# Splitting the streamed weight pieces into high and low parts ahead of the matmuls that use them

A Trainium2 kernel in raw Bass, reviewed for correctness before it was run.

## The reference

~~~python
import numpy as np
import jax
import jax.numpy as jnp
def _softmax(x, axis=-1):
    return jax.nn.softmax(x, axis=axis)
def _gelu(x):
    return jax.nn.gelu(x, approximate=True)
def _silu(x):
    return jax.nn.silu(x)
def _sigmoid(x):
    return jax.nn.sigmoid(x)
def _layernorm(x, axis=-1, eps=1e-05):
    m = jnp.mean(x, axis=axis, keepdims=True)
    v = jnp.var(x, axis=axis, keepdims=True)
    return (x - m) / jnp.sqrt(v + eps)
def _scatter_add(tgt, idx, src, axis=0):
    return tgt.at[idx].add(src)
def _segment_sum(src, seg, n):
    return jax.ops.segment_sum(src, seg, n)
kernel_name = 'mk_gnn_ffn_d1_gnn_r8_c8ba6a'
def setup_inputs(seed: int=0):
    np.random.seed(seed)
    _w = jnp.asarray
    def _rec_inputs():
        import jax
        import jax.numpy as jnp
        _gk = jax.random.key(seed)
        x = -0.0005963 + 1.001 * jax.random.normal(jax.random.fold_in(_gk, 1), (384, 1024), jnp.float32)
        src = jax.random.randint(jax.random.fold_in(_gk, 2), (6144,), 0, 384, jnp.int32)
        dst = jax.random.randint(jax.random.fold_in(_gk, 3), (6144,), 0, 384, jnp.int32)
        _o = jnp.argsort(dst, stable=True)
        src = src[_o]
        dst = dst[_o]
        edge_type_5 = jax.random.randint(jax.random.fold_in(_gk, 12), (6144,), 0, 5, jnp.int32)
        return (x, src, dst, edge_type_5)
    x, src, dst, edge_type_5 = _rec_inputs()
    def _L0_gnn_setup():
        import jax, jax.numpy as jnp
        import numpy as np
        N = 384
        E = 12288
        IN_F = 1024
        OUT_F = 1024
        H = 16
        D = OUT_F // H
        NUM_ETYPES = 4
        def _build_mask(edge_index, edge_type, edge_type_weights, dtype):
            src, dst = (edge_index[0], edge_index[1])
            w = jax.nn.softplus(edge_type_weights)
            mask = jnp.full((N, N), -jnp.inf, dtype=dtype)
            mask = mask.at[src, dst].set(w[edge_type - 1])
            diag = jnp.diagonal(mask)
            idx = jnp.arange(N)
            mask = mask.at[idx, idx].set(jnp.where(jnp.isneginf(diag), w[3], diag))
            return mask
        key = jax.random.key(seed)
        ks = jax.random.split(key, 20)
        p = lambda k, shape: jax.random.normal(k, shape, dtype=jnp.float32) * 0.02
        return {'x': jax.random.normal(ks[0], (N, IN_F), dtype=jnp.float32), 'edge_index': jax.random.randint(ks[1], (2, E), 0, N), 'edge_type': jax.random.randint(ks[2], (E,), 1, NUM_ETYPES + 1), 'edge_type_weights': jnp.ones((NUM_ETYPES,), jnp.float32) + 0.1 * jax.random.normal(ks[3], (NUM_ETYPES,), dtype=jnp.float32), 'wq': p(ks[4], (OUT_F, IN_F)), 'bq': p(ks[5], (OUT_F,)), 'wk': p(ks[6], (OUT_F, IN_F)), 'bk': p(ks[7], (OUT_F,)), 'wv': p(ks[8], (OUT_F, IN_F)), 'bv': p(ks[9], (OUT_F,)), 'wiq': p(ks[10], (OUT_F, OUT_F)), 'biq': p(ks[11], (OUT_F,)), 'wik': p(ks[12], (OUT_F, OUT_F)), 'bik': p(ks[13], (OUT_F,)), 'wiv': p(ks[14], (OUT_F, OUT_F)), 'biv': p(ks[15], (OUT_F,)), 'wo': p(ks[16], (OUT_F, OUT_F)), 'bo': p(ks[17], (OUT_F,))}
    _L0_gnn_all = _L0_gnn_setup()
    _L0_gnn_in = {k: v for k, v in _L0_gnn_all.items() if k in ('edge_type_weights', 'wq', 'bq', 'wk', 'bk', 'wv', 'bv', 'wiq', 'biq', 'wik', 'bik', 'wiv', 'biv', 'wo', 'bo')}
    del _L0_gnn_all
    def _L0_ffn_setup():
        import jax, jax.numpy as jnp
        import numpy as np
        B, S, D = (1, 256, 1024)
        E, F = (16, 1024)
        NG, TKG, K = (4, 2, 4)
        NSH = 2
        SCALE = 2.5
        STD = 0.02
        EPG = E // NG
        def _route(x_flat, router_w, bias):
            logits = x_flat.astype(jnp.float32) @ router_w.T
            scores = jax.nn.sigmoid(logits)
            s = scores + bias[None, :]
            sg = s.reshape(-1, NG, EPG)
            group_score = jax.lax.top_k(sg, 2)[0].sum(-1)
            gidx = jax.lax.top_k(group_score, TKG)[1]
            gmask = jnp.sum(jax.nn.one_hot(gidx, NG, dtype=jnp.float32), axis=1) > 0
            emask = jnp.repeat(gmask, EPG, axis=1)
            masked = jnp.where(emask, s, -1.0)
            topk_idx = jax.lax.top_k(masked, K)[1]
            tw = jnp.take_along_axis(scores, topk_idx, axis=1)
            tw = tw / (tw.sum(-1, keepdims=True) + 1e-20)
            tw = tw * SCALE
            return (topk_idx, tw)
        key = jax.random.key(seed)
        ks = jax.random.split(key, 8)
        return {'hidden_states': jax.random.normal(ks[0], (B, S, D), jnp.float32), 'router_w': jax.random.normal(ks[1], (E, D), jnp.float32) * STD, 'bias': jnp.zeros((E,), jnp.float32), 'gate_w': jax.random.normal(ks[2], (E, D, F), jnp.float32) * STD, 'up_w': jax.random.normal(ks[3], (E, D, F), jnp.float32) * STD, 'down_w': jax.random.normal(ks[4], (E, F, D), jnp.float32) * STD, 'sh_gate_w': jax.random.normal(ks[5], (D, NSH * F), jnp.float32) * STD, 'sh_up_w': jax.random.normal(ks[6], (D, NSH * F), jnp.float32) * STD, 'sh_down_w': jax.random.normal(ks[7], (NSH * F, D), jnp.float32) * STD}
    _L0_ffn_all = _L0_ffn_setup()
    _L0_ffn_in = {k: v for k, v in _L0_ffn_all.items() if k in ('router_w', 'bias', 'gate_w', 'up_w', 'down_w', 'sh_gate_w', 'sh_up_w', 'sh_down_w')}
    del _L0_ffn_all
    return {'x': x, 'src': src, 'dst': dst, 'edge_type_5': edge_type_5, 'L0_gnn_edge_type_weights': _L0_gnn_in['edge_type_weights'], 'L0_gnn_wq': _L0_gnn_in['wq'], 'L0_gnn_bq': _L0_gnn_in['bq'], 'L0_gnn_wk': _L0_gnn_in['wk'], 'L0_gnn_bk': _L0_gnn_in['bk'], 'L0_gnn_wv': _L0_gnn_in['wv'], 'L0_gnn_bv': _L0_gnn_in['bv'], 'L0_gnn_wiq': _L0_gnn_in['wiq'], 'L0_gnn_biq': _L0_gnn_in['biq'], 'L0_gnn_wik': _L0_gnn_in['wik'], 'L0_gnn_bik': _L0_gnn_in['bik'], 'L0_gnn_wiv': _L0_gnn_in['wiv'], 'L0_gnn_biv': _L0_gnn_in['biv'], 'L0_gnn_wo': _L0_gnn_in['wo'], 'L0_gnn_bo': _L0_gnn_in['bo'], 'L0_ffn_router_w': _L0_ffn_in['router_w'], 'L0_ffn_bias': _L0_ffn_in['bias'], 'L0_ffn_gate_w': _L0_ffn_in['gate_w'], 'L0_ffn_up_w': _L0_ffn_in['up_w'], 'L0_ffn_down_w': _L0_ffn_in['down_w'], 'L0_ffn_sh_gate_w': _L0_ffn_in['sh_gate_w'], 'L0_ffn_sh_up_w': _L0_ffn_in['sh_up_w'], 'L0_ffn_sh_down_w': _L0_ffn_in['sh_down_w']}
def reference(x, src, dst, edge_type_5, L0_gnn_edge_type_weights, L0_gnn_wq, L0_gnn_bq, L0_gnn_wk, L0_gnn_bk, L0_gnn_wv, L0_gnn_bv, L0_gnn_wiq, L0_gnn_biq, L0_gnn_wik, L0_gnn_bik, L0_gnn_wiv, L0_gnn_biv, L0_gnn_wo, L0_gnn_bo, L0_ffn_router_w, L0_ffn_bias, L0_ffn_gate_w, L0_ffn_up_w, L0_ffn_down_w, L0_ffn_sh_gate_w, L0_ffn_sh_up_w, L0_ffn_sh_down_w):
    import jax
    import jax.numpy as jnp
    def _L0_gnn_ref(x, edge_index, edge_type, edge_type_weights, wq, bq, wk, bk, wv, bv, wiq, biq, wik, bik, wiv, biv, wo, bo):
        import jax, jax.numpy as jnp
        import numpy as np
        N = 384
        E = 12288
        IN_F = 1024
        OUT_F = 1024
        H = 16
        D = OUT_F // H
        NUM_ETYPES = 4
        def _build_mask(edge_index, edge_type, edge_type_weights, dtype):
            src, dst = (edge_index[0], edge_index[1])
            w = jax.nn.softplus(edge_type_weights)
            mask = jnp.full((N, N), -jnp.inf, dtype=dtype)
            mask = mask.at[src, dst].set(w[edge_type - 1])
            diag = jnp.diagonal(mask)
            idx = jnp.arange(N)
            mask = mask.at[idx, idx].set(jnp.where(jnp.isneginf(diag), w[3], diag))
            return mask
        q = x @ wq.T + bq
        k = x @ wk.T + bk
        v = x @ wv.T + bv
        q2 = (q @ wiq.T + biq).reshape(N, H, D).transpose(1, 0, 2)
        k2 = (k @ wik.T + bik).reshape(N, H, D).transpose(1, 0, 2)
        v2 = (v @ wiv.T + biv).reshape(N, H, D).transpose(1, 0, 2)
        mask = _build_mask(edge_index, edge_type, edge_type_weights, x.dtype)
        scale = 1.0 / np.sqrt(D).astype(np.float32)
        scores = jnp.einsum('hnd,hmd->hnm', q2, k2) * scale + mask[None]
        attn = jax.nn.softmax(scores, axis=-1)
        out = jnp.einsum('hnm,hmd->hnd', attn, v2)
        out = out.transpose(1, 0, 2).reshape(N, OUT_F)
        return out @ wo.T + bo
    def _L0_ffn_ref(hidden_states, router_w, bias, gate_w, up_w, down_w, sh_gate_w, sh_up_w, sh_down_w):
        import jax, jax.numpy as jnp
        import numpy as np
        B, S, D = (1, 256, 1024)
        E, F = (16, 1024)
        NG, TKG, K = (4, 2, 4)
        NSH = 2
        SCALE = 2.5
        STD = 0.02
        EPG = E // NG
        def _route(x_flat, router_w, bias):
            logits = x_flat.astype(jnp.float32) @ router_w.T
            scores = jax.nn.sigmoid(logits)
            s = scores + bias[None, :]
            sg = s.reshape(-1, NG, EPG)
            group_score = jax.lax.top_k(sg, 2)[0].sum(-1)
            gidx = jax.lax.top_k(group_score, TKG)[1]
            gmask = jnp.sum(jax.nn.one_hot(gidx, NG, dtype=jnp.float32), axis=1) > 0
            emask = jnp.repeat(gmask, EPG, axis=1)
            masked = jnp.where(emask, s, -1.0)
            topk_idx = jax.lax.top_k(masked, K)[1]
            tw = jnp.take_along_axis(scores, topk_idx, axis=1)
            tw = tw / (tw.sum(-1, keepdims=True) + 1e-20)
            tw = tw * SCALE
            return (topk_idx, tw)
        x = hidden_states.reshape(-1, D)
        topk_idx, tw = _route(x, router_w, bias)
        combine = (jax.nn.one_hot(topk_idx, E, dtype=tw.dtype) * tw[..., None]).sum(1)
        h = jnp.einsum('td,edf->etf', x, gate_w)
        u = jnp.einsum('td,edf->etf', x, up_w)
        y = jnp.einsum('etf,efd->etd', jax.nn.silu(h) * u, down_w)
        routed = jnp.einsum('etd,te->td', y, combine)
        sh = jax.nn.silu(x @ sh_gate_w) * (x @ sh_up_w) @ sh_down_w
        return (routed + sh).reshape(hidden_states.shape)
    edge_index = jnp.stack([src, dst])
    x = x + _L0_gnn_ref(_layernorm(x, axis=-1), edge_index, edge_type_5, L0_gnn_edge_type_weights, L0_gnn_wq, L0_gnn_bq, L0_gnn_wk, L0_gnn_bk, L0_gnn_wv, L0_gnn_bv, L0_gnn_wiq, L0_gnn_biq, L0_gnn_wik, L0_gnn_bik, L0_gnn_wiv, L0_gnn_biv, L0_gnn_wo, L0_gnn_bo)
    x = x + _L0_ffn_ref(_layernorm(x, axis=-1)[None], L0_ffn_router_w, L0_ffn_bias, L0_ffn_gate_w, L0_ffn_up_w, L0_ffn_down_w, L0_ffn_sh_gate_w, L0_ffn_sh_up_w, L0_ffn_sh_down_w)[0]
    return x
_drawn_inputs = setup_inputs
def setup_inputs(seed=0):
    import zlib
    import numpy as np
    out = dict(_drawn_inputs(seed))
    spreads = {'L0_ffn_bias': (0.0, 0.1)}
    factors = {'L0_gnn_edge_type_weights': 3.87,
     'L0_gnn_wq': 2.988,
     'L0_gnn_bq': 8.0,
     'L0_gnn_wk': 2.908,
     'L0_gnn_bk': 8.0,
     'L0_gnn_bv': 3.981,
     'L0_gnn_wiq': 3.44,
     'L0_gnn_biq': 8.0,
     'L0_gnn_wik': 3.354,
     'L0_gnn_bik': 8.0}
    for name, (base, spread) in spreads.items():
        noise = np.random.default_rng([zlib.crc32(name.encode()), seed]).standard_normal(out[name].shape)
        drawn = base * np.exp(spread * noise) if base else spread * noise
        out[name] = jnp.asarray(drawn.astype(out[name].dtype))
    for name, factor in factors.items():
        out[name] = (out[name] * factor).astype(out[name].dtype)
    return out
~~~

## The kernel before

This version passed the check below.

~~~python
from contextlib import ExitStack
import numpy as np
import concourse.bass as bass
from concourse import mybir
from concourse.alu_op_type import AluOpType as ALU
F32 = mybir.dt.float32
F32R = mybir.dt.float32r
BF16 = mybir.dt.bfloat16
I32 = mybir.dt.int32
ACT = mybir.ActivationFunctionType
AX = mybir.AxisListType
P = 128
N = 384
NT = N // P
D = 1024
KT = D // P
HEADS = 16
DH = D // HEADS
EDGES = 6144
EC = EDGES // P
SUPER = 8
NS = EC // SUPER
EXPERTS = 16
GROUPS = 4
GSIZE = EXPERTS // GROUPS
SHARED = 2
ROUTE_SCALE = 2.5
EPS = 1e-5
ABSENT = -1.0e30
HALF = 512
KPIECE = 4
RAW = 4
SPLIT = 3
class Lane:
    def __init__(self, sem):
        self.sem, self.count, self.steps, self.waited = sem, 0, [], {}
    def wait(self, *tokens):
        for sem, value in tokens:
            if self.waited.get(id(sem), 0) < value:
                self.waited[id(sem)] = value
                self.steps.append(lambda e, s=sem, v=value: e.wait_ge(s, v))
    def run(self, step):
        self.steps.append(step)
    def do(self, step):
        self.count += 1
        self.steps.append(lambda e: step(e).then_inc(self.sem, 1))
        return self.sem, self.count
    def chain(self, step):
        done = self.do(step)
        self.wait(done)
        return done
    def emit(self, engine):
        for step in self.steps:
            step(engine)
class Arrival:
    def __init__(self, sem):
        self.sem, self.count = sem, 0
    def load(self, lane, out, in_):
        self.count += 16
        lane.run(lambda e: e.dma_start(out, in_).then_inc(self.sem, 16))
        return self.sem, self.count
def build(nc, A, out):
    with ExitStack() as ctx, ExitStack() as gnn_buffers:
        def sb(name, shape, dt=F32, scope=ctx):
            return scope.enter_context(nc.sbuf_tensor(name, shape, dt))
        def sem(name):
            return ctx.enter_context(nc.semaphore(name))
        bank = [ctx.enter_context(nc.psum_tensor(f"bank{i}", [P, HALF], F32)) for i in range(8)]
        bank_read = [None] * 8
        raw = sb("raw", [P, RAW, KPIECE, HALF])
        w_hi = sb("w_hi", [P, SPLIT, KPIECE, HALF], F32R)
        w_lo = sb("w_lo", [P, SPLIT, KPIECE, HALF], F32R)
        in_hi = sb("in_hi", [P, KT, N], F32R)
        in_lo = sb("in_lo", [P, KT, N], F32R)
        x_rows = sb("x_rows", [P, NT, D])
        ident = sb("ident", [P, P])
        stats = sb("stats", [P, NT, 2, 6])
        meanvar = sb("meanvar", [P, NT, 2])
        rstd = sb("rstd", [P, NT])
        half_neg = sb("half_neg", [P, NT])
        row_bias = sb("row_bias", [P, D])
        cols = sb("cols", [P, 5, KT])
        g = gnn_buffers
        mid_hi = sb("mid_hi", [P, KT, N], F32R, g)
        mid_lo = sb("mid_lo", [P, KT, N], F32R, g)
        q2 = sb("q2", [P, KT, N], F32, g)
        rows = q2[:].rearrange("p k n -> p (k n)").rearrange("p (t d) -> p t d", t=NT)
        k2 = sb("k2", [P, KT, N], F32, g)
        mask8 = sb("mask8", [P, NT, N], F32, g)
        sums = sb("sums", [P, 4, 2], F32, g)
        etw = sb("etw", [P, 6, 4], F32, g)
        with ExitStack() as edge_buffers:
            b = edge_buffers
            src_row = sb("src_row", [P, SUPER * P], I32, b)
            dst_row = sb("dst_row", [P, SUPER * P], I32, b)
            key_row = sb("key_row", [P, SUPER * P], F32, b)
            later = sb("later", [P, SUPER * P], BF16, b)
            same = sb("same", [P, SUPER * P], BF16, b)
            onehot_src = sb("onehot_src", [P, 2, N], BF16, b)
            onehot_dst = sb("onehot_dst", [P, 2, N], BF16, b)
            node = sb("node", [P, N], F32, b)
            diag = sb("diag", [P, NT, N], F32, b)
            ecol_i = sb("ecol_i", [P, 3, EC], I32, b)
            ecol = sb("ecol", [P, 8, EC], F32, b)
        with ExitStack() as attention_buffers:
            b = attention_buffers
            v2 = sb("v2", [P, NT, D], F32, b)
            score = sb("score", [P, 2, N], F32, b)
            prob = sb("prob", [P, 3, N], F32, b)
            prob_t = sb("prob_t", [P, 2, NT, N], F32, b)
        gnn_buffers.close()
        act_hi = sb("act_hi", [P, KT, N], F32R)
        act_lo = sb("act_lo", [P, KT, N], F32R)
        rows2 = sb("rows2", [P, NT, D])
        gated = sb("gated", [P, NT, HALF])
        hidden = sb("hidden", [P, 2, HALF])
        router_raw = sb("router_raw", [P, KT, EXPERTS])
        router_hi = sb("router_hi", [P, KT, EXPERTS], F32R)
        router_lo = sb("router_lo", [P, KT, EXPERTS], F32R)
        e_bias = sb("e_bias", [P, EXPERTS])
        prob_e = sb("prob_e", [P, NT, EXPERTS])
        r = [sb(f"route{i}", [P, NT, EXPERTS]) for i in range(4)]
        gs = sb("gs", [P, NT, 6, GROUPS])
        beats = sb("beats", [P, EXPERTS, EXPERTS])
        beats2 = sb("beats2", [P, EXPERTS, EXPERTS])
        earlier = sb("earlier", [P, EXPERTS, EXPERTS])
        combine = sb("combine", [P, NT, EXPERTS])
        denom = sb("denom", [P, NT])
        pe, act, dve, pool = (Lane(sem(f"{n}_done")) for n in ("tensor", "scalar", "vector", "gpsimd"))
        sync = Lane(None)
        raw_in = [Arrival(sem(f"raw_in{i}")) for i in range(RAW)]
        pieces = []
        raw_free = [None] * RAW
        split_free = [None] * SPLIT
        def matrix(w, halves=(0, 1)):
            return [w.rearrange("(k p) f -> p k f", p=P)[:, kh * KPIECE:(kh + 1) * KPIECE,
                                                         c * HALF:(c + 1) * HALF]
                    for c in halves for kh in range(KT // KPIECE)]
        for w in ("wq", "wiq", "wk", "wik", "wv", "wiv", "wo"):
            pieces += matrix(A[w])
        def unit_matrices(u):
            if u < SHARED:
                cut = slice(u * D, (u + 1) * D)
                return A["sh_gate"][:, cut], A["sh_up"][:, cut], A["sh_down"][cut, :]
            return A["gate"][u - SHARED], A["up"][u - SHARED], A["down"][u - SHARED]
        UNITS = SHARED + EXPERTS
        for u in range(UNITS):
            gate, up, down = unit_matrices(u)
            for c in range(2):
                pieces += matrix(gate, (c,)) + matrix(up, (c,))
            pieces += matrix(down)
        loaded, taken = [], [0]
        def load_ahead(upto):
            while len(loaded) < min(upto, len(pieces)):
                i = len(loaded)
                s = i % RAW
                if raw_free[s]:
                    sync.wait(raw_free[s])
                loaded.append(raw_in[s].load(sync, raw[:, s], pieces[i]))
        def next_piece():
            i = taken[0]
            taken[0] += 1
            load_ahead(i + 1)
            s, t = i % RAW, i % SPLIT
            act.wait(loaded[i])
            if split_free[t]:
                act.wait(split_free[t])
            hi = act.do(lambda e: e.activation(w_hi[:, t], raw[:, s], ACT.Copy))
            dve.wait(hi)
            lo = dve.do(lambda e: e.tensor_tensor(w_lo[:, t], raw[:, s], w_hi[:, t].bitcast(F32),
                                                  ALU.subtract))
            raw_free[s] = lo
            load_ahead(i + 1 + RAW)
            return t, (hi, lo)
        def piece_done(t, done):
            split_free[t] = done
        PASSES = ((0, 0), (1, 0), (0, 1))
        def product_rows(source, evacuate, banks, tiles=range(NT), behind=()):
            for kh in range(KT // KPIECE):
                t, ready = next_piece()
                pe.wait(*ready)
                for i in tiles:
                    bk = banks[i]
                    if kh == 0 and bank_read[bk]:
                        pe.wait(bank_read[bk])
                    for n in range(KPIECE):
                        k = kh * KPIECE + n
                        for m, (a, w) in enumerate(PASSES):
                            first, last = k == 0 and m == 0, k == KT - 1 and m == 2
                            step = (lambda e, bk=bk, k=k, i=i, a=a, w=w, n=n, t=t, first=first, last=last:
                                    e.matmul(bank[bk][:], source[a][:, k, i * P:(i + 1) * P],
                                             (w_hi, w_lo)[w][:, t, n], start=first, stop=last))
                            if n == KPIECE - 1 and m == 2:
                                done = pe.do(step)
                            else:
                                pe.run(step)
                    if kh == KT // KPIECE - 1:
                        bank_read[bk] = evacuate(i, bk, done)
                piece_done(t, done)
                if kh == 0:
                    for work in behind:
                        work()
        turn = [0]
        def product_cols(source, c, evacuate):
            ring = (3, 4, 5, 6, 7)
            banks = [ring[(turn[0] + m) % 5] for m in range(4)]
            turn[0] += 4
            for kh in range(KT // KPIECE):
                t, ready = next_piece()
                pe.wait(*ready)
                for f in range(HALF // P):
                    bk = banks[f]
                    if kh == 0 and bank_read[bk]:
                        pe.wait(bank_read[bk])
                    for n in range(KPIECE):
                        k = kh * KPIECE + n
                        for m, (a, w) in enumerate(PASSES):
                            first, last = k == 0 and m == 0, k == KT - 1 and m == 2
                            step = (lambda e, bk=bk, k=k, f=f, a=a, w=w, n=n, t=t, first=first, last=last:
                                    e.matmul(bank[bk][:, 0:N], (w_hi, w_lo)[w][:, t, n, f * P:(f + 1) * P],
                                             source[a][:, k, :], start=first, stop=last))
                            if n == KPIECE - 1 and m == 2:
                                done = pe.do(step)
                            else:
                                pe.run(step)
                    if kh == KT // KPIECE - 1:
                        bank_read[bk] = evacuate(c * (HALF // P) + f, bk, done)
                piece_done(t, done)
                yield
        small = Arrival(sem("small_in"))
        for i, name in enumerate(("bq", "biq", "bk", "bik", "bv")):
            got_small = small.load(sync, cols[:, i, :], A[name])
        got_small = small.load(sync, x_rows[:], A["x"].rearrange("(t p) d -> p t d", p=P))
        for i, name in enumerate(("src_cols", "dst_cols", "type_cols")):
            got_small = small.load(sync, ecol_i[:, i, :], A[name])
        got_small = small.load(sync, etw[:, 0, :], A["etw"].partition_broadcast(P))
        load_ahead(RAW)
        row_in = Arrival(sem("edge_rows_in"))
        bias_in = Arrival(sem("bias_in"))
        biv_in = bias_in.load(sync, row_bias[:], A["biv"].partition_broadcast(P))
        zeroed = pool.do(lambda e: e.memset(ident[:], 0.0))
        pool.chain(lambda e: e.memset(diag[:], 0.0))
        have_ident = pool.do(lambda e: e.affine_select(out=ident[:], in_=ident[:], compare_op=ALU.not_equal,
                                                       fill=1.0, base=0, pattern=[[-1, P]],
                                                       channel_multiplier=1))
        have_diag = pool.do(lambda e: e.affine_select(out=diag[:], in_=diag[:], compare_op=ALU.not_equal,
                                                      fill=0.5, base=0, pattern=[[P, NT], [-1, N]],
                                                      channel_multiplier=1))
        have_node = pool.do(lambda e: e.iota(node[:], pattern=[[1, N]], base=0, channel_multiplier=0,
                                             allow_small_or_imprecise_dtypes=True))
        pool.chain(lambda e: e.memset(later[:], 1.0))
        have_later = pool.do(lambda e: e.affine_select(out=later[:], in_=later[:], compare_op=ALU.is_gt,
                                                       fill=0.0, base=0, pattern=[[1, SUPER * P]],
                                                       channel_multiplier=-1))
        have_half = pool.chain(lambda e: e.memset(half_neg[:], -0.5))
        def layer_norm(target, ready):
            dve.wait(ready)
            for i in range(NT):
                for hh in range(2):
                    stat = dve.do(lambda e, i=i, hh=hh: e.bn_stats(stats[:, i, hh, :],
                                                                   x_rows[:, i, hh * HALF:(hh + 1) * HALF]))
            dve.wait(stat)
            for i in range(NT):
                agg = dve.do(lambda e, i=i: e.bn_aggr(meanvar[:, i, :],
                                                      stats[:, i].rearrange("p a b -> p (a b)")))
            dve.wait(agg)
            var = dve.do(lambda e: e.tensor_scalar(rstd[:], meanvar[:, :, 1], EPS, None, ALU.add))
            pool.wait(var, have_half)
            power = pool.do(lambda e: e.tensor_tensor(rstd[:], rstd[:], half_neg[:], ALU.pow))
            dve.wait(power)
            done = []
            for i in range(NT):
                done.append(dve.do(lambda e, i=i: e.tensor_scalar(target[:, i, :], x_rows[:, i, :],
                                                                  meanvar[:, i, 0:1], rstd[:, i:i + 1],
                                                                  ALU.subtract, ALU.mult)))
            return done
        def split_out(bk, width, hi, lo, ready, bias=None):
            act.wait(ready)
            if bias is None:
                h = act.do(lambda e: e.activation(hi, bank[bk][:, 0:width], ACT.Copy))
                dve.wait(h)
                return dve.do(lambda e: e.tensor_tensor(lo, bank[bk][:, 0:width], hi.bitcast(F32), ALU.subtract))
            h = act.do(lambda e: e.activation(hi, bank[bk][:, 0:width], ACT.Identity, bias=bias))
            dve.wait(h)
            return dve.do(lambda e: e.scalar_tensor_tensor(lo, bank[bk][:, 0:width], bias, hi.bitcast(F32),
                                                           ALU.add, ALU.subtract))
        def transpose_rows(source, ready, banks):
            pe.wait(have_ident, *ready)
            for k in range(KT):
                bk = banks[k % len(banks)]
                if bank_read[bk]:
                    pe.wait(bank_read[bk])
                for i in range(NT):
                    done = pe.do(lambda e, i=i, k=k, bk=bk: e.transpose(
                        bank[bk][:, i * P:(i + 1) * P], source[:, i, k * P:(k + 1) * P], ident[:]))
                got = bank_read[bk] = split_out(bk, N, in_hi[:, k, :], in_lo[:, k, :], done)
            return got
        dve.wait(got_small)
        act.wait(got_small)
        dve.chain(lambda e: e.tensor_scalar(etw[:, 1, :], etw[:, 0, :], -1.0, None, ALU.mult))
        d = dve.chain(lambda e: e.tensor_tensor(etw[:, 1, :], etw[:, 1, :], etw[:, 0, :], ALU.min))
        act.wait(d)
        act.chain(lambda e: e.activation(etw[:, 2, :], etw[:, 1, :], ACT.Exp))
        a = act.do(lambda e: e.activation(etw[:, 3, :], etw[:, 2, :], ACT.Ln, bias=1.0))
        dve.chain(lambda e: e.tensor_scalar(etw[:, 4, :], etw[:, 0, :], 0.0, None, ALU.max))
        dve.wait(a)
        dve.chain(lambda e: e.tensor_tensor(etw[:, 4, :], etw[:, 4, :], etw[:, 3, :], ALU.add))
        have_w8 = dve.chain(lambda e: e.tensor_scalar(etw[:, 5, :], etw[:, 4, :], 8.0, None, ALU.mult))
        for i in range(3):
            last = dve.do(lambda e, i=i: e.tensor_copy(ecol[:, i, :], ecol_i[:, i, :]))
        for s in range(NS):
            last = dve.do(lambda e, s=s: e.memset(ecol[:, 6, s * SUPER:(s + 1) * SUPER], float(16 ** s)))
        dve.wait(last)
        have_key = dve.do(lambda e: e.scalar_tensor_tensor(ecol[:, 3, :], ecol[:, 0, :], float(N), ecol[:, 1, :],
                                                           ALU.mult, ALU.add))
        dve.chain(lambda e: e.tensor_scalar(ecol[:, 4, :], ecol[:, 2, :], 1.0, 1.0, ALU.is_equal, ALU.mult))
        for kind, code in ((2, 2.0), (3, 4.0), (4, 8.0), (0, 8.0)):
            dve.chain(lambda e, kind=kind, code=code: e.tensor_scalar(
                ecol[:, 5, :], ecol[:, 2, :], float(kind), code, ALU.is_equal, ALU.mult))
            dve.chain(lambda e: e.tensor_tensor(ecol[:, 4, :], ecol[:, 4, :], ecol[:, 5, :], ALU.add))
        dve.chain(lambda e: e.tensor_tensor(ecol[:, 4, :], ecol[:, 4, :], ecol[:, 6, :], ALU.mult))
        edge_state = dict(product=None)
        def edge_rows(s):
            if edge_state.get("rows_read"):
                sync.wait(edge_state["rows_read"])
            row_in.load(sync, src_row[:], A["src"][s * SUPER * P:(s + 1) * SUPER * P].partition_broadcast(P))
            got = row_in.load(sync, dst_row[:], A["dst"][s * SUPER * P:(s + 1) * SUPER * P].partition_broadcast(P))
            dve.wait(got, have_later)
            key = dve.chain(lambda e: e.scalar_tensor_tensor(key_row[:], src_row[:], float(N), dst_row[:],
                                                             ALU.mult, ALU.add))
            edge_state["rows_read"] = key
            for j in range(SUPER):
                c, width = s * SUPER + j, (SUPER - j) * P
                last = dve.chain(lambda e, c=c, j=j, width=width: e.scalar_tensor_tensor(
                    same[:, 0:width], key_row[:, j * P:], ecol[:, 3, c:c + 1], later[:, 0:width],
                    ALU.is_equal, ALU.mult, accum_out=ecol[:, 7, c:c + 1]))
            cut = slice(s * SUPER, (s + 1) * SUPER)
            dve.chain(lambda e: e.scalar_tensor_tensor(ecol[:, 4, cut], ecol[:, 7, cut], 0.0, ecol[:, 4, cut],
                                                       ALU.is_equal, ALU.mult))
        def edge_chunk(c):
            o = c % 2
            if c >= 2:
                dve.wait(edge_state[c - 2])
            dve.wait(have_node)
            dve.do(lambda e: e.tensor_scalar(onehot_src[:, o], node[:], ecol[:, 0, c:c + 1], None, ALU.is_equal))
            hot = dve.do(lambda e: e.tensor_scalar(onehot_dst[:, o], node[:], ecol[:, 1, c:c + 1],
                                                   ecol[:, 4, c:c + 1], ALU.is_equal, ALU.mult))
            pe.wait(hot)
            for i in range(NT):
                done = pe.do(lambda e, i=i: e.matmul(bank[i][:, 0:N], onehot_src[:, o, i * P:(i + 1) * P],
                                                     onehot_dst[:, o], start=(c == 0), stop=(c == EC - 1)))
            edge_state[c] = done
        def edge_mask():
            digits = k2[:].rearrange("p k n -> p (k n)")[:, 0:NT * N].rearrange("p (t n) -> p t n", t=NT)
            kind = k2[:].rearrange("p k n -> p (k n)")[:, NT * N:2 * NT * N].rearrange("p (t n) -> p t n", t=NT)
            dve.wait(edge_state[EC - 1], have_diag, have_w8)
            for i in range(NT):
                last = bank_read[i] = dve.do(lambda e, i=i: e.tensor_tensor(digits[:, i], bank[i][:, 0:N],
                                                                            diag[:, i], ALU.max))
            dve.wait(last)
            dve.do(lambda e: e.tensor_scalar(mask8[:], digits, 0.0, 8.0 * ABSENT, ALU.is_equal, ALU.mult))
            dve.chain(lambda e: e.tensor_scalar(kind.bitcast(I32), digits.bitcast(I32), 23, 3,
                                                ALU.logical_shift_right, ALU.bitwise_and))
            for w, code in enumerate((3.0, 0.0, 1.0, 2.0)):
                dve.chain(lambda e, w=w, code=code: e.tensor_scalar(
                    digits, kind.bitcast(I32), code, etw[:, 5, w:w + 1], ALU.is_equal, ALU.mult))
                last = dve.chain(lambda e: e.tensor_tensor(mask8[:], mask8[:], digits, ALU.add))
            return last
        normed = layer_norm(rows, got_small)
        transpose_rows(rows, normed, (3, 4, 5, 6, 7))
        x_in, mid = (in_hi, in_lo), (mid_hi, mid_lo)
        def to_mid(col):
            return lambda k, bk, done: split_out(bk, N, mid_hi[:, k, :], mid_lo[:, k, :], done,
                                                 bias=cols[:, col, k:k + 1])
        def to_plain(target, col):
            def evacuate(k, bk, done):
                act.wait(done)
                return act.do(lambda e: e.activation(target[:, k, :], bank[bk][:, 0:N], ACT.Identity,
                                                     bias=cols[:, col, k:k + 1]))
            return evacuate
        edge_work = []
        for s in range(NS):
            edge_work.append(lambda s=s: edge_rows(s))
            edge_work += [lambda c=c: edge_chunk(c) for c in range(s * SUPER, (s + 1) * SUPER)]
        def between():
            for _ in range(3):
                if edge_work:
                    edge_work.pop(0)()
        act.wait(got_small)
        evacuations = [(x_in, to_mid(0)), (mid, to_plain(q2, 1)), (x_in, to_mid(2)), (mid, to_plain(k2, 3)),
                       (x_in, to_mid(4))]
        have_mask = None
        for n, (source, evacuate) in enumerate(evacuations):
            if n == 3:
                while edge_work:
                    edge_work.pop(0)()
                have_mask = edge_mask()
                act.wait(have_mask)
            for c in range(2):
                for _ in product_cols(source, c, evacuate):
                    between()
        def to_v2(c):
            def evacuate(i, bk, done):
                dve.wait(done, biv_in)
                return dve.do(lambda e: e.tensor_tensor(v2[:, i, c * HALF:(c + 1) * HALF], bank[bk][:],
                                                        row_bias[:, c * HALF:(c + 1) * HALF], ALU.add))
            return evacuate
        for c in range(2):
            product_rows(mid, to_v2(c), (0, 1, 2) if c else (3, 4, 5))
        have_v2 = bank_read[2]
        sync.wait(have_v2)
        bo_in = bias_in.load(sync, row_bias[:], A["bo"].partition_broadcast(P))
        pe.wait((act.sem, act.count), have_v2)
        units = [(h, i) for h in range(HEADS) for i in range(NT)]
        token = {}
        def scores(n):
            h, i = units[n]
            base, k = (h % 2) * DH, h // 2
            bk = n % 3
            if bank_read[bk]:
                pe.wait(bank_read[bk])
            token["s", n] = pe.do(lambda e: e.matmul(bank[bk][:, 0:N], q2[base:base + DH, k, i * P:(i + 1) * P],
                                                     k2[base:base + DH, k, :], start=True, stop=True))
        def softmax(n):
            bk, o, q, pb = n % 3, n % 2, n % 4, n % 3
            if n >= 2:
                dve.wait(token["e", n - 2])
            dve.wait(token["s", n], have_mask)
            m = bank_read[bk] = dve.do(lambda e: e.tensor_tensor_reduce(
                out=score[:, o], in0=bank[bk][:, 0:N], in1=mask8[:, units[n][1]],
                scale=-1.0 / 8.0, scalar=3.0e38, op0=ALU.add, op1=ALU.min, accum_out=sums[:, q, 0:1]))
            act.wait(m)
            if n >= 3:
                act.wait(token["t", n - 3])
            token["e", n] = act.do(lambda e: e.activation(prob[:, pb], score[:, o], ACT.Exp, scale=-1.0,
                                                          bias=sums[:, q, 0:1], accum_out=sums[:, q, 1:2]))
            dve.wait(token["e", n])
            dve.chain(lambda e: e.reciprocal(sums[:, q, 1:2], sums[:, q, 1:2]))
            token["p", n] = dve.do(lambda e: e.tensor_scalar(prob[:, pb], prob[:, pb], sums[:, q, 1:2], None, ALU.mult))
        def turn_probabilities(n):
            h, i = units[n]
            bk, o = 3 + n % 2, n % 3
            if bank_read[bk]:
                pe.wait(bank_read[bk])
            pe.wait(token["p", n])
            for m in range(NT):
                done = pe.do(lambda e, m=m: e.transpose(bank[bk][:, m * P:(m + 1) * P],
                                                        prob[:, o, m * P:(m + 1) * P], ident[:]))
            token["t", n] = done
            act.wait(done)
            if h >= 2:
                act.wait(token["o", h - 2])
            for m in range(1):
                bank_read[bk] = token["c", n] = act.do(lambda e: e.activation(
                    prob_t[:, h % 2, :, i * P:(i + 1) * P],
                    bank[bk][:, 0:N].rearrange("p (m n) -> p m n", m=NT), ACT.Copy))
        def attend(h):
            bk = 5 + (h // 2) % 2
            base = (h % 2) * DH
            if h % 2 == 0 and bank_read[bk]:
                pe.wait(bank_read[bk])
            pe.wait(token["c", NT * h + NT - 1])
            for m in range(NT):
                done = pe.do(lambda e, m=m: e.matmul(bank[bk][base:base + DH, 0:N], v2[:, m, h * DH:(h + 1) * DH],
                                                     prob_t[:, h % 2, m, :], start=(m == 0), stop=(m == NT - 1)))
            token["o", h] = done
            if h % 2:
                bank_read[bk] = split_out(bk, N, in_hi[:, h // 2, :], in_lo[:, h // 2, :], done)
        AHEAD = 2
        for n in range(len(units) + AHEAD + 1):
            if n < len(units):
                scores(n)
            if n >= AHEAD and n - AHEAD < len(units):
                turn_probabilities(n - AHEAD)
                if units[n - AHEAD][1] == NT - 1 and units[n - AHEAD][0] > 0:
                    attend(units[n - AHEAD][0] - 1)
            if n < len(units):
                softmax(n)
        attend(HEADS - 1)
        def to_residual(c):
            cut = slice(c * HALF, (c + 1) * HALF)
            def evacuate(i, bk, done):
                dve.wait(done, bo_in)
                got = dve.do(lambda e: e.tensor_tensor(v2[:, i, cut], bank[bk][:], row_bias[:, cut], ALU.add))
                dve.wait(got)
                token["x", i, c] = dve.do(lambda e: e.tensor_tensor(x_rows[:, i, cut], x_rows[:, i, cut],
                                                                   v2[:, i, cut], ALU.add))
                return got
            return evacuate
        pe.wait(bank_read[5], bank_read[6])
        for c in range(2):
            product_rows(x_in, to_residual(c), (0, 1, 2) if c else (3, 4, 7))
        normed = layer_norm(rows2, token["x", NT - 1, 1])
        sync.wait(token["x", NT - 1, 1])
        small.load(sync, router_raw[:], A["router"].rearrange("(k p) e -> p k e", p=P))
        got_router = small.load(sync, e_bias[:], A["e_bias"].partition_broadcast(P))
        act.wait(got_router)
        dve.wait(got_router)
        hi = act.do(lambda e: e.activation(router_hi[:], router_raw[:], ACT.Copy))
        dve.wait(hi)
        have_router = dve.do(lambda e: e.tensor_tensor(router_lo[:], router_raw[:], router_hi[:].bitcast(F32),
                                                       ALU.subtract))
        turned = transpose_rows(rows2, normed, (6, 7))
        pool.wait(token["x", NT - 1, 1])
        pool.chain(lambda e: e.memset(earlier[:], 1.0))
        have_earlier = pool.do(lambda e: e.affine_select(
            out=earlier[:], in_=earlier[:], compare_op=ALU.is_gt, fill=0.0, base=0,
            pattern=[[1, EXPERTS], [-1, EXPERTS]], channel_multiplier=0))
        pe.wait(turned, have_router, bank_read[0])
        for i in range(NT):
            for k in range(KT):
                for m, (a, w) in enumerate(PASSES):
                    done = pe.do(lambda e, i=i, k=k, m=m, a=a, w=w: e.matmul(
                        bank[0][:, i * EXPERTS:(i + 1) * EXPERTS], x_in[a][:, k, i * P:(i + 1) * P],
                        (router_hi, router_lo)[w][:, k, :], start=(k == 0 and m == 0),
                        stop=(k == KT - 1 and m == 2)))
        act.wait(done)
        bank_read[0] = sig = act.do(lambda e: e.activation(
            prob_e[:], bank[0][:, 0:NT * EXPERTS].rearrange("p (t e) -> p t e", t=NT), ACT.Sigmoid))
        def route():
            dve.wait(sig, got_router, have_earlier)
            s_, masked, chosen, tmp = r
            for i in range(NT):
                last = dve.do(lambda e, i=i: e.tensor_tensor(s_[:, i], prob_e[:, i], e_bias[:], ALU.add))
            dve.wait(last)
            four = s_[:].rearrange("p t (g s) -> p t g s", s=GSIZE)
            a_, b_, c_, d_ = (four[:, :, :, j] for j in range(GSIZE))
            dve.do(lambda e: e.tensor_tensor(gs[:, :, 0], a_, b_, ALU.max))
            dve.do(lambda e: e.tensor_tensor(gs[:, :, 1], a_, b_, ALU.min))
            dve.do(lambda e: e.tensor_tensor(gs[:, :, 2], c_, d_, ALU.max))
            dve.chain(lambda e: e.tensor_tensor(gs[:, :, 3], c_, d_, ALU.min))
            dve.do(lambda e: e.tensor_tensor(gs[:, :, 4], gs[:, :, 0], gs[:, :, 2], ALU.max))
            dve.do(lambda e: e.tensor_tensor(gs[:, :, 5], gs[:, :, 0], gs[:, :, 2], ALU.min))
            dve.chain(lambda e: e.tensor_tensor(gs[:, :, 1], gs[:, :, 1], gs[:, :, 3], ALU.max))
            dve.chain(lambda e: e.tensor_tensor(gs[:, :, 5], gs[:, :, 5], gs[:, :, 1], ALU.max))
            dve.chain(lambda e: e.tensor_tensor(gs[:, :, 0], gs[:, :, 4], gs[:, :, 5], ALU.add))
            def rank_of(values, n, result):
                rival = values.unsqueeze(1).to_broadcast([P, n, n])
                own = values.unsqueeze(2).to_broadcast([P, n, n])
                bb, b2 = beats[:, 0:n, 0:n], beats2[:, 0:n, 0:n]
                dve.do(lambda e: e.tensor_tensor(bb, rival, own, ALU.is_gt))
                dve.chain(lambda e: e.tensor_tensor(b2, rival, own, ALU.is_equal))
                dve.chain(lambda e: e.tensor_tensor(b2, b2, earlier[:, 0:n, 0:n], ALU.mult))
                dve.chain(lambda e: e.tensor_tensor(bb, bb, b2, ALU.add))
                dve.chain(lambda e: e.tensor_reduce(result, bb, AX.X, ALU.add))
            for i in range(NT):
                rank_of(gs[:, i, 0], GROUPS, gs[:, i, 1])
            dve.chain(lambda e: e.tensor_scalar(gs[:, :, 2], gs[:, :, 1], 1.5, None, ALU.is_lt))
            dve.chain(lambda e: e.tensor_scalar(gs[:, :, 3], gs[:, :, 2], -1.0, None, ALU.add))
            for i in range(NT):
                inside = gs[:, i, 2].unsqueeze(2).to_broadcast([P, GROUPS, GSIZE])
                less = gs[:, i, 3].unsqueeze(2).to_broadcast([P, GROUPS, GSIZE])
                dve.chain(lambda e, i=i, inside=inside: e.tensor_tensor(
                    masked[:, i].rearrange("p (g s) -> p g s", s=GSIZE), four[:, i], inside, ALU.mult))
                dve.chain(lambda e, i=i, less=less: e.tensor_tensor(
                    masked[:, i].rearrange("p (g s) -> p g s", s=GSIZE),
                    masked[:, i].rearrange("p (g s) -> p g s", s=GSIZE), less, ALU.add))
            for i in range(NT):
                rank_of(masked[:, i], EXPERTS, tmp[:, i])
            dve.chain(lambda e: e.tensor_scalar(chosen[:], tmp[:], GSIZE - 0.5, None, ALU.is_lt))
            dve.chain(lambda e: e.tensor_tensor(tmp[:], chosen[:], prob_e[:], ALU.mult))
            dve.chain(lambda e: e.tensor_reduce(denom[:], tmp[:], AX.X, ALU.add))
            dve.chain(lambda e: e.tensor_scalar(denom[:], denom[:], 1e-20, None, ALU.add))
            dve.chain(lambda e: e.reciprocal(denom[:], denom[:]))
            for i in range(NT):
                last = dve.do(lambda e, i=i: e.tensor_scalar(combine[:, i], tmp[:, i], denom[:, i:i + 1],
                                                             ROUTE_SCALE, ALU.mult, ALU.mult))
            dve.wait(last)
        deferred = []
        state = dict(hidden=0)
        hidden_read = [None, None]
        def unit(u):
            weight = None if u < SHARED else u - SHARED
            for c in range(2):
                silu = {}
                def gate_out(i, bk, done):
                    act.wait(done)
                    if ("h", i) in token:
                        act.wait(token["h", i])
                    silu[i] = act.do(lambda e: e.activation(gated[:, i], bank[bk][:], ACT.Silu))
                    return silu[i]
                def up_out(i, bk, done, c=c):
                    o = state["hidden"] % 2
                    state["hidden"] += 1
                    dve.wait(done, silu[i])
                    if hidden_read[o]:
                        dve.wait(hidden_read[o])
                    h = token["h", i] = dve.do(lambda e: e.tensor_tensor(hidden[:, o], bank[bk][:], gated[:, i],
                                                                        ALU.mult))
                    tb = 6 + o
                    pe_work = lambda: turn_hidden(c, i, o, tb, h)
                    if len(deferred) >= 1:
                        deferred.pop(0)()
                    deferred.append(pe_work)
                    return h
                product_rows(x_in, gate_out, (0, 1, 2), behind=tuple(deferred))
                deferred.clear()
                product_rows(x_in, up_out, (3, 4, 5))
            def down_out(c):
                def evacuate(i, bk, done):
                    cut = slice(c * HALF, (c + 1) * HALF)
                    dve.wait(done)
                    if weight is None:
                        return dve.do(lambda e: e.tensor_tensor(x_rows[:, i, cut], bank[bk][:], x_rows[:, i, cut],
                                                                ALU.add))
                    return dve.do(lambda e: e.scalar_tensor_tensor(
                        x_rows[:, i, cut], bank[bk][:], combine[:, i, weight:weight + 1], x_rows[:, i, cut],
                        ALU.mult, ALU.add))
                return evacuate
            while deferred:
                deferred.pop(0)()
            dve.wait((dve.sem, dve.count))
            pe.wait((dve.sem, dve.count))
            product_rows((act_hi, act_lo), down_out(0), (0, 1, 2))
            product_rows((act_hi, act_lo), down_out(1), (3, 4, 5))
        def turn_hidden(c, i, o, tb, ready):
            pe.wait(ready)
            if bank_read[tb]:
                pe.wait(bank_read[tb])
            for m in range(HALF // P):
                done = pe.do(lambda e, m=m: e.transpose(bank[tb][:, m * P:(m + 1) * P],
                                                        hidden[:, o, m * P:(m + 1) * P], ident[:]))
            hidden_read[o] = done
            ks = slice(c * (HALF // P), (c + 1) * (HALF // P))
            hi, lo = act_hi[:, ks, i * P:(i + 1) * P], act_lo[:, ks, i * P:(i + 1) * P]
            four = bank[tb][:].rearrange("p (k n) -> p k n", n=P)
            act.wait(done)
            h = act.do(lambda e: e.activation(hi, four, ACT.Copy))
            dve.wait(h)
            bank_read[tb] = dve.do(lambda e: e.tensor_tensor(lo, four, hi.bitcast(F32), ALU.subtract))
        unit(0)
        route()
        for u in range(1, UNITS):
            unit(u)
        assert taken[0] == len(pieces)
        sync.wait((dve.sem, dve.count))
        out_done = Arrival(sem("out_done"))
        written = out_done.load(sync, out.rearrange("(t p) d -> p t d", p=P), x_rows[:])
        sync.wait(written)
        block = ctx.enter_context(nc.Block())
        block.sync(sync.emit)
        block.gpsimd(pool.emit)
        block.scalar(act.emit)
        block.vector(dve.emit)
        block.tensor(pe.emit)
def kernel(**inputs):
    import concourse.bacc as bacc
    from concourse.bass_utils import run_bass_kernel_spmd
    def get(name):
        return np.ascontiguousarray(inputs[name])
    def columns(v):
        return np.ascontiguousarray(v.reshape(-1, P).T)
    arrays = {"x": get("x"), "src": get("src"), "dst": get("dst"),
              "src_cols": columns(get("src")), "dst_cols": columns(get("dst")),
              "type_cols": columns(get("edge_type_5")), "etw": get("L0_gnn_edge_type_weights")}
    for name in ("wq", "wk", "wv", "wiq", "wik", "wiv", "wo"):
        arrays[name] = np.ascontiguousarray(get("L0_gnn_" + name).T)
    for name in ("bq", "bk", "bv", "biq", "bik"):
        arrays[name] = columns(get("L0_gnn_" + name))
    arrays.update(biv=get("L0_gnn_biv"), bo=get("L0_gnn_bo"),
                  router=np.ascontiguousarray(get("L0_ffn_router_w").T), e_bias=get("L0_ffn_bias"),
                  gate=get("L0_ffn_gate_w"), up=get("L0_ffn_up_w"), down=get("L0_ffn_down_w"),
                  sh_gate=get("L0_ffn_sh_gate_w"), sh_up=get("L0_ffn_sh_up_w"),
                  sh_down=get("L0_ffn_sh_down_w"))
    nc = bacc.Bacc("TRN2", target_bir_lowering=False, num_devices=1)
    aps = {name: nc.dram_tensor("in_" + name, a.shape, mybir.dt.from_np(a.dtype), kind="ExternalInput").ap()
           for name, a in arrays.items()}
    out = nc.dram_tensor("result", (N, D), F32, kind="ExternalOutput").ap()
    build(nc, aps, out)
    ran = run_bass_kernel_spmd(nc, [{"in_" + name: a for name, a in arrays.items()}], core_ids=[0])
    return ran.results[0]["result"]
~~~

## The change

The change takes the high/low split of each streamed weight piece out of the moment of use and runs it up to two pieces ahead. ScalarE and VectorE are meant to prepare later pieces in the three `w_hi`/`w_lo` slots while TensorE is still multiplying the current one. `split_ahead` keeps the slot and raw-buffer waits and records the `(hi, lo)` tokens in `splits`. `next_piece` then only tops up the queue and returns the tokens of its own piece.

~~~diff
--- before.py
+++ after.py
@@ -156,23 +156,29 @@
                 s = i % RAW
                 if raw_free[s]:
                     sync.wait(raw_free[s])
                 loaded.append(raw_in[s].load(sync, raw[:, s], pieces[i]))
+        splits = []
+        def split_ahead(upto):
+            while len(splits) < min(upto, len(pieces)):
+                i = len(splits)
+                load_ahead(i + 1)
+                s, t = i % RAW, i % SPLIT
+                act.wait(loaded[i])
+                if split_free[t]:
+                    act.wait(split_free[t])
+                hi = act.do(lambda e, s=s, t=t: e.activation(w_hi[:, t], raw[:, s], ACT.Copy))
+                dve.wait(hi)
+                lo = dve.do(lambda e, s=s, t=t: e.tensor_tensor(
+                    w_lo[:, t], raw[:, s], w_hi[:, t].bitcast(F32), ALU.subtract))
+                raw_free[s] = lo
+                splits.append((hi, lo))
+                load_ahead(i + 1 + RAW)
         def next_piece():
             i = taken[0]
             taken[0] += 1
-            load_ahead(i + 1)
-            s, t = i % RAW, i % SPLIT
-            act.wait(loaded[i])
-            if split_free[t]:
-                act.wait(split_free[t])
-            hi = act.do(lambda e: e.activation(w_hi[:, t], raw[:, s], ACT.Copy))
-            dve.wait(hi)
-            lo = dve.do(lambda e: e.tensor_tensor(w_lo[:, t], raw[:, s], w_hi[:, t].bitcast(F32),
-                                                  ALU.subtract))
-            raw_free[s] = lo
-            load_ahead(i + 1 + RAW)
-            return t, (hi, lo)
+            split_ahead(i + SPLIT)
+            return i % SPLIT, splits[i]
         def piece_done(t, done):
             split_free[t] = done
         PASSES = ((0, 0), (1, 0), (0, 1))
         def product_rows(source, evacuate, banks, tiles=range(NT), behind=()):
~~~

## The check

The check is the build for the chip, then a run in the instruction-level simulator with its race detector on. The run must end, and the outputs must be finite and agree with the reference within bounds. The ways it can end:

A. it passes
B. a data race: two accesses to the same memory (SBUF, PSUM or DRAM) that nothing orders, a PSUM bank conflict among them
C. a semaphore race: a wait that different increments can meet, or an increment or clear that is not ordered with a wait and can change what the wait sees
D. deadlock or hang: instructions wait on each other for ever, whether the build finds the cycle, the simulator stops, or the run times out
E. NaN or inf turns up in an output or on the way
F. wrong values: finite, but they differ from the reference by more than the check allows
G. a read of memory that was never written or still holds another tile's data, or an access out of bounds
H. the build refuses the kernel: no space, an operand or instruction that the hardware rules do not allow, or a check of the builder such as low-precision accumulation
I. the chip stops the program with an error

## The review, before the run

**Split slots.** `next_piece(i)` calls `split_ahead(i + SPLIT)`, so piece i+2 is the newest one split. It uses slot (i+2)%3, last held by piece i-1. Both product functions call `piece_done(t, done)` before the next `next_piece`, so `split_free` holds piece i-1's token. Safe.

**Raw slots.** `raw_free[s] = lo` is set before `load_ahead(i + 1 + RAW)` reloads that slot, and `lo` follows `hi`, which follows `loaded[i]`. Each raw slot has its own semaphore with one load in flight. Safe.

**Closures.** `s` and `t` are bound as lambda defaults, which the new loop needs. Safe.

**Deadlock.** Every wait names a token of an instruction already appended, so emission order is itself a valid schedule. At the tail, `min(upto, len(pieces))` stops the splits.

**What `pe.wait(*ready)` used to order.** Before the change, `hi` and `lo` were appended at the moment of use, after every earlier evacuation on ScalarE and VectorE. Waiting on those cumulative counts also ordered TensorE after the writes of its other operand. Now the tokens of piece i come from `next_piece(i-2)`, so evacuations appended since then are not covered. Each product whose source was just produced must be checked.

- First product from `x_in`: pieces 0–2 are split after `transpose_rows`. Safe.
- `mid` into `q2` (pieces 4–7): the `between()` after piece 3 runs `edge_rows(1)`, then chunks 8 and 9. `pe.wait(hot)` there names VectorE tokens later than all eight `mid_lo` writes. Safe.
- `mid` into `k2`: the remaining edge chunks drain first, again with `pe.wait(hot)`. Safe.
- Attention: explicit `pe.wait((act.sem, act.count), have_v2)`. Safe.
- `wo`: explicit `pe.wait(bank_read[5], bank_read[6])`. Safe.
- Router and experts: `pe.wait(turned, ...)`, and `pe.wait((dve.sem, dve.count))` before the down products. Safe.
- `mid` into `v2`: no edge work is left and no explicit wait exists.

**The `v2` product with numbers.** The fifth column product, `(x_in, to_mid(4))`, takes pieces 16–19.
- Its second call has turn 36, so banks 4, 5, 6, 7 hold `mid` k = 4, 5, 6, 7.
- Its first call left k = 3 in bank 3.
- `product_rows(mid, to_v2(0), (3, 4, 5))` takes pieces 20 and 21.

At kh = 0, TensorE waits on `bank_read` of banks 3, 4 and 5, which are the `lo` tokens of k = 3, 4 and 5. It reads k = 0..3, which is covered.

At kh = 1 it reads `source[a][:, k, ...]` for k = 4..7. Bank waits are made only at kh = 0, so `pe.wait(*ready)` with `splits[21]` is all that is added. That split was appended by `next_piece(19)`, before the evacuation loop that writes k = 4..7.

TensorE has therefore observed VectorE only up to the `lo` of k = 5, and ScalarE only up to its `hi`. The ScalarE writes of `mid_hi[:, 6]` and `mid_hi[:, 7]`, and the VectorE writes of `mid_lo[:, 6]` and `mid_lo[:, 7]`, have no ordering against these reads. The Trainium skill's architecture page states that engines run in parallel and synchronize only through semaphores.

In practice 36 matmuls of piece 20 stand in between, so the values are probably right. Nothing guarantees that, and a detector based on ordering should report it.

**Write-after-read on `mid`.** ScalarE waits on a later TensorE token before overwriting. Safe.

**PSUM.** Bank reuse still waits on `bank_read`. Safe.

**Numerics, shapes, SBUF space.** Unchanged.

The least trusted place is `product_rows(mid, to_v2(c), ...)` at c = 0, kh = 1.

A 6%, B 87%, C 1%, D 2%, E 1%, F 2%, G 1%, H 0%, I 0%.

Forecast: B

## The result

The version failed with a data race.

~~~text
RaceCondition: Single-core race (core 0)
READ(mid_hi) without proper synchronization with prior op WRITE(mid_hi) which is Activation instruction #71, but this READ is only synchronized with Activation instructions through #70.
Prior Instruction I-747 : ACT Activation wait:S[tensor_done]>=247 out=[dt.float32r@mid_hi_set+2304:[[3072, 128], [1, 384]]] in=[dt.float32@bank6_set:[[512, 128], [1, 384]], dt.float32@cols_set+38:[[40, 128], [1, 1]], 1, 0] func=ActivationFunctionType.Identity  update:S[scalar_done]++1
Current Instruction I-5408 :  PE Matmult out=[dt.float32@bank3_set:[[512, 128], [1, 512]]] in=[dt.float32r@w_hi_set+1024:[[6144, 128], [1, 512]], dt.float32r@mid_hi_set+2304:[[3072, 128], [1, 128]]] start_tensor_calc=False stop_tensor_calc=False tile_size=(128, 128) tile_position=(0, 0) 
~~~

## Why

The tool's message can be counted out exactly.

**The write.** `mid_hi_set+2304` with rows of 3072 elements is k = 2304 / 384 = 6. The bias `cols_set+38` is column 4, entry 6, since 38 = 4·8 + 6. So this is `to_mid(4)` evacuating k = 6 from bank 6, in the second call of the fifth column product.

**The read.** `w_hi_set+1024` is slot t = 0, n = 2. The output is bank 3 and the operand is `mid_hi` at k = 6, tile i = 0. Slot 0 is piece 21 (21 % 3 = 0). This is kh = 1 of `product_rows(mid, to_v2(c), (0, 1, 2) if c else (3, 4, 5))` at c = 0.

**The number 71.** ScalarE increments before and at that write:
- 2 for `Exp` and `Ln`
- 8 for `transpose_rows`
- 22 splits (pieces 0–21)
- 32 evacuations of the first four products
- 7 for k = 0..6 of the fifth

These total 71. The evacuation of k = 5 is therefore #70.

**Why TensorE knows only #70.** `next_piece` runs `split_ahead(i + SPLIT)`, so piece 21 was split by `next_piece(19)`, before k = 4..7 were evacuated. Its `hi` is #68. `pe.wait(*ready)` for piece 21 thus covers ScalarE only through #68.

The bank waits, made only under `if kh == 0 and bank_read[bk]:`, go further. Banks 3, 4 and 5 hold the `lo` tokens of k = 3, 4 and 5. The `lo` of k = 5 follows its `hi`, which is #70. At kh = 1 the reads of k = 4 and 5 are ordered, and the first read of k = 6 is not. That is the reported instruction.

**What the old code did.** It appended `hi` and `lo` at the moment of use, after all earlier evacuations on ScalarE and VectorE. Waiting on those cumulative counts ordered TensorE after the writes of `mid` as well, although no line asked for that. Moving the split earlier removed this unstated edge. The bank slots, split slots, raw slots and lambda defaults have nothing to do with the fault.

**Repair (not run).** No repair is shown. The smallest is an explicit wait before the `v2` loop:

`pe.wait(bank_read[7])`

The second call of the fifth product starts at turn 36 and uses banks 4, 5, 6 and 7, so bank 7's token is the `lo` of k = 7. It comes after every `mid_lo` write on VectorE, which itself waited for every `mid_hi` write on ScalarE. By the code this makes the reads wait for the data and closes this gap. A sturdier form would have each product wait on the last write of its own `source`. The second `v2` call needs nothing more, because piece 22 is split by `next_piece(20)`, after all evacuations.

**Not settled.** The report stops at one pair. By the code, `mid_hi` at k = 7 and `mid_lo` at k = 6 and 7 have the same gap, but no run shows it. Whether the values came out right is not shown, nor whether anything later in the kernel also races.

## On a chip

The hazard is real, not only the checker's: the Trainium skill's architecture overview says the engines run in parallel and synchronize only through semaphores, so TensorE could read stale `mid` at k = 6 or 7 if ScalarE or VectorE ran late. The result would be wrong values with no error. That harm is inferred from the skill page and the code; no chip run is shown, and the usual timing may well hide it.

## The review in hindsight

The review was right, in letter and in place. The deciding step was to ask what else `pe.wait(*ready)` had been ordering, then to check each product whose source had just been written. That left `product_rows(mid, to_v2(c), ...)` at c = 0, kh = 1. Its statement that TensorE had observed VectorE only up to the `lo` of k = 5, "and ScalarE only up to its `hi`", is the tool's "only synchronized with Activation instructions through #70".

Its remark on slack, "36 matmuls of piece 20 stand in between", counts those matmuls rightly but is loose as a margin. TensorE's last wait that has any bearing is on bank 5's token, before tile 2 of piece 20. After it come only 12 matmuls of that tile and 6 of piece 21 (k = 4 and 5) before the read of k = 6. The margin after the last ordered point is half what the review gave, and "the values are probably right" was not shown by anything.

## What to carry to other kernels

When work is moved earlier on an engine with one cumulative semaphore, its token no longer covers the work it was moved ahead of. For each wait on that token, list what it ordered besides the buffer it names, and check each such buffer for an edge of its own. Here the weight token had also been ordering the other matmul operand, and several of the products that stayed ordered did so through other waits, such as those of the edge work. Give each consumer an explicit wait on the last write of each operand, by each engine that writes it, before moving the work.
